# A change to a kernel

A Trainium2 kernel in raw Bass. Each change is traced through the code before it is run; then its result is given, and at the end why.

## The inputs

From the reference program:

~~~python
kernel_name = 'mk_conv_seq_d2_conv_nchw512_r4_e050a8'
~~~

The reference program's inputs, by name, type and shape:

~~~text
x: float32 [2, 128, 32, 32]
L0_conv_bn1_g: float32 [128]
L0_conv_bn1_b: float32 [128]
L0_conv_bn2_g: float32 [128]
L0_conv_bn2_b: float32 [128]
L0_conv_qw: float32 [8, 16, 16]
L0_conv_kw: float32 [8, 16, 16]
L0_conv_vw: float32 [8, 16, 16]
L0_conv_out_w: float32 [128, 128]
L0_conv_out_b: float32 [128]
L0_conv_off_dw_w: float32 [16, 1, 6, 6]
L0_conv_off_dw_b: float32 [16]
L0_conv_off_pw_w: float32 [2, 16]
L0_conv_cpb_w1: float32 [2, 32]
L0_conv_cpb_b1: float32 [32]
L0_conv_cpb_w2: float32 [32, 32]
L0_conv_cpb_b2: float32 [32]
L0_conv_cpb_w3: float32 [32, 1]
L0_conv_cpb_b3: float32 [1]
L0_conv_mlp_w1: float32 [512, 128]
L0_conv_mlp_b1: float32 [512]
L0_conv_mlp_w2: float32 [128, 512]
L0_conv_mlp_b2: float32 [128]
L1_conv_bn1_g: float32 [128]
L1_conv_bn1_b: float32 [128]
L1_conv_bn2_g: float32 [128]
L1_conv_bn2_b: float32 [128]
L1_conv_qw: float32 [8, 16, 16]
L1_conv_kw: float32 [8, 16, 16]
L1_conv_vw: float32 [8, 16, 16]
L1_conv_out_w: float32 [128, 128]
L1_conv_out_b: float32 [128]
L1_conv_off_dw_w: float32 [16, 1, 6, 6]
L1_conv_off_dw_b: float32 [16]
L1_conv_off_pw_w: float32 [2, 16]
L1_conv_cpb_w1: float32 [2, 32]
L1_conv_cpb_b1: float32 [32]
L1_conv_cpb_w2: float32 [32, 32]
L1_conv_cpb_b2: float32 [32]
L1_conv_cpb_w3: float32 [32, 1]
L1_conv_cpb_b3: float32 [1]
L1_conv_mlp_w1: float32 [512, 128]
L1_conv_mlp_b1: float32 [512]
L1_conv_mlp_w2: float32 [128, 512]
L1_conv_mlp_b2: float32 [128]
~~~

## The kernel

This version passes the check below. Parts that the changes do not touch are left out, as marked.

~~~python
from contextlib import ExitStack
import numpy as np
import concourse.bass as bass
from concourse import mybir
F32 = mybir.dt.float32
F32R = mybir.dt.float32r
BF16 = mybir.dt.bfloat16
ALU = mybir.AluOpType
ACT = mybir.ActivationFunctionType
AX_X = mybir.AxisListType.X
LAYERS, B, C, H, W = 2, 2, 128, 32, 32
G, DH = 8, 16
HW = H * W
KS, DF = 6, 4
HD = WD = 8
NKV = HD * WD
HID = 32
FF = 4 * C
OFF_SCALE = 4.0
EPS = 1e-05
PAD = H + 2
SEGS = LAYERS * B
PAIRS = G // 2
UNITS = SEGS * PAIRS
ROWS = CT = 4
STRIDES = 8
PHASES = 2 * UNITS
UNIT_STEPS = 2 * STRIDES
SEG_STEPS = PAIRS * UNIT_STEPS
ALL_STEPS = SEGS * SEG_STEPS
HALF = HW // 2
CHUNKS = HW // 128
MLP_PARTS = FF // 128
UPS = MLP_PARTS // 2
H1_BUFS = 3
H2_BUFS = 2
RING = 3
PRODUCTS = ((0, 0), (0, 1), (0, 2), (1, 0), (1, 1), (2, 0))
FY_ROWS = len(PRODUCTS) * CT
BIAS_ROWS = (FY_ROWS, FY_ROWS + 1, FY_ROWS + 2)
VEC = ["bn1_g", "bn1_b", "bn2_g", "bn2_b", "out_b", "mlp_b2", "dw_b", "w1x", "w1y", "b1", "b3"]
# ... lines 42 to 47 left out
WCOLS = _at
MLP_AT = COLS["mlp_w1"][0]
EARLY = COLS["qw"][1]
CONST, _at = {}, 0
for _name, _n in [("ident", 128), ("gridq", W), ("gridkv", 2), ("neg_x", 1), ("neg_y", CHUNKS), ("ones", 32), ("own", 2),
                  ("part", 3), ("is_bias", 1), ("own_key", 128)]:
    CONST[_name] = (_at, _at + _n)
    _at += _n
CCOLS = _at
BEFORE_SLOTS = {
# ... lines 58 to 68 left out
AFTER_SLOTS = {
# ... lines 70 to 73 left out
SOFTMAX_SLOTS = {("pe", "scores_t"): 2, ("dve", "score_max"): 4, ("pool", "widen_max"): 3,
                 ("pe", "max_off"): 4, ("act", "exp"): 4}
TERMS_SLOT = 12
PROLOGUE = {
# ... lines 78 to 82 left out
LATE_SLOTS = {("dve", "hat_products", 0): 2, ("dve", "hat_products", 1): 2,
              ("pe", "sample", 0): 3, ("dve", "sample_out", 0): 4, ("pe", "keys_values", 0): 5,
              ("act", "keys_values_out", 0): 5}
LAST = 2 * SEGS - 1
PART = HALF // 2
TAIL_SLOTS = {
# ... lines 89 to 94 left out
QK_STRIDE = 6
def plan():
    at = {e: {} for e in ("pe", "act", "dve", "pool")}
    parts = {}
    for (engine, stage, part) in list(BEFORE_SLOTS) + list(AFTER_SLOTS):
        parts[engine, stage] = max(parts.get((engine, stage), 0), part + 1)
    def put(engine, step, stage, n):
        at[engine].setdefault(step, []).append((stage, n))
# ... lines 103 to 121 left out
    for seg in range(1, SEGS):
# ... lines 123 to 125 left out
PLAN = plan()
LAST_STEP = max(max(at) for at in PLAN.values())
RELEASES = {"up_last": MLP_PARTS, "spread": 2, "keys_values": 5, "attend": 2, "mlp_up": 2}
RING_STAGES = ("u_rows", "q", "image_t", "offset", "spread", "sample", "keys_values", "scores_t", "attend",
               "project", "mlp_up", "mlp_down", "up_last")
def ring():
    free = list(range(RING))
    place, filled, emptied = {}, [0] * RING, [0] * RING
    def fill(stage, n):
        pair = free.pop(0)
        before = emptied[pair]
        filled[pair] += 1
        emptied[pair] += RELEASES.get(stage, 1)
        place[stage, n] = (pair, filled[pair], before, emptied[pair])
        return pair
    second = None
    for step in range(-1, LAST_STEP + 1):
        first = fill("z", 2 * step) if 0 <= step < ALL_STEPS else None
        behind, second = second, fill("z", 2 * step + 1) if 0 <= step < ALL_STEPS else None
        free += [pair for pair in (behind, first) if pair is not None]
        for stage, n in PLAN["pe"].get(step, []):
            if (stage, n) == ("attend", LAST):
# ... lines 148 to 153 left out
PLACE = ring()
def build(nc, x_in, consts, weights, x_out, features_dram, fy_dram, reciprocals_dram):
    with ExitStack() as ctx:
        def sb(name, shape, dt=F32):
            return ctx.enter_context(nc.sbuf_tensor(name, shape, dt))
        def ps(name, n):
            return ctx.enter_context(nc.psum_tensor(name, [128, n], F32))
        def sem(name):
            return ctx.enter_context(nc.semaphore(name))
        const = sb("const", [128, CCOLS])
        wts = [sb(f"wts{l}", [128, WCOLS]) for l in range(LAYERS)]
        x = [sb(f"x{b}", [128, HW]) for b in range(B)]
        scale = sb("scale", [128, LAYERS, 2])
        work = sb("work", [128, HW])
        xn = xn2 = attended = work
        qpad = [sb(f"qpad{p}", [128, PAD, PAD]) for p in range(2)]
        image_t = sb("image_t", [128, CHUNKS, C])
        conv_prod = sb("conv_prod", [128, NKV, KS * KS])
        conv = sb("conv", [128, NKV])
        conv_act = sb("conv_act", [128, NKV])
        tanh = sb("tanh", [128, 2, PAIRS])
        coord = sb("coord", [128, 4, 2 * PAIRS])
        pos = sb("pos", [128, 2 * PAIRS, W])
        pos_log = pos_abs = sb("pos_abs", [128, 2 * PAIRS, W])
        feat = pos_sign = sb("pos_sign", [128, 2 * PAIRS, W])
        fy_part = [sb(f"fy_part{s}", [128, PAIRS, W], BF16) for s in range(3)]
        fy_rest = sb("fy_rest", [128, PAIRS, W])
        hat_x = sb("hat_x", [128, 512])
        big = sb("big", [128, MLP_PARTS * HW])
        mlp_h = big[:].rearrange("p (c n) -> p c n", n=HW)
        hat_y = big[:].rearrange("p (k n) -> p k n", k=CHUNKS)
        bilinear = hat_y
        att_sum = sb("att_sum", [128, HW])
        att_den = sb("att_den", [128, HW])
        packed_sums = sb("packed_sums", [128, G * HALF // 128])
        key_y = work[:, 0:512]
        sampled = sb("sampled", [128, 2, NKV])
        keys_t = [sb(f"keys_t{p}", [128, PAIRS, 128]) for p in range(2)]
        values = [sb(f"values{p}", [128, C]) for p in range(2)]
        hxy = [sb(f"hxy{p}", [128, 2, CT, STRIDES, W]) for p in range(2)]
        hx, hy = [hxy[p][:, 0] for p in range(2)], [hxy[p][:, 1] for p in range(2)]
        fy = [sb(f"fy{p}", [128, STRIDES, PAIRS, H], BF16) for p in range(2)]
        h1 = [sb(f"h1_{k}", [128, CT, HALF]) for k in range(H1_BUFS)]
        h2 = [[sb(f"h2_{j}{k}", [128, ROWS // 2, HALF]) for k in range(H2_BUFS)] for j in range(2)]
        w1y_of_key = sb("w1y_of_key", [128, 128])
        u_full = sb("u_full", [128, 128])
        u_rest = sb("u_rest", [128, 128])
        u_part = [sb(f"u_part{s}", [128, 128], BF16) for s in range(3)]
        u_rows = [sb(f"u_rows{l}", [128, 128], BF16) for l in range(LAYERS)]
        neg_max = [sb(f"neg_max{k}", [128, CHUNKS]) for k in range(2)]
        neg_max_wide = sb("neg_max_wide", [128, CHUNKS, NKV], F32R)
        ident_r = sb("ident_r", [128, 128], F32R)
        probs = sb("probs", [128, PAIRS, HW])
        pairs = [ps(f"pair{k}", HW) for k in range(RING)]
        scores = [ps(f"scores{k}", HALF) for k in range(2)]
        const_loaded = sem("const_loaded")
        x_loaded = [sem(f"x_loaded{b}") for b in range(B)]
        early_loaded = [sem(f"early_loaded{l}") for l in range(LAYERS)]
        late_loaded = [sem(f"late_loaded{l}") for l in range(LAYERS)]
        setup_done = sem("setup_done")
        borders_zeroed = sem("borders_zeroed")
        ones_set = sem("ones_set")
        ones_stored = sem("ones_stored")
        xn_ready = sem("xn_ready")
        conv_multiplied = [sem(f"conv_multiplied{k}") for k in range(2)]
        conv_ready = sem("conv_ready")
        gelu_ready = sem("gelu_ready")
        pos_ready = sem("pos_ready")
        logs_ready = sem("logs_ready")
        feat_ready = sem("feat_ready")
        feat_stored = sem("feat_stored")
        fy_ready = sem("fy_ready")
        fy_stored = sem("fy_stored")
        hats_ready = sem("hats_ready")
        hat_x_ready = sem("hat_x_ready")
        bilinear_ready = [sem(f"bilinear_ready{k}") for k in range(2)]
        distances_ready = sem("distances_ready")
        feat_loaded = [sem(f"feat_loaded{p}") for p in range(2)]
        fy_loaded = sem("fy_loaded")
        terms_ready = sem("terms_ready")
        w1y_ready = sem("w1y_ready")
        u_ready = sem("u_ready")
        pair_filled = [sem(f"pair_filled{k}") for k in range(RING)]
        pair_emptied = [sem(f"pair_emptied{k}") for k in range(RING)]
        h1_ready = sem("h1_ready")
        h1_used = sem("h1_used")
        bias_added = sem("bias_added")
        qk_added = sem("qk_added")
        scores_copied = sem("scores_copied")
        max_widened = sem("max_widened")
        max_taken_off = sem("max_taken_off")
        exp_ready = sem("exp_ready")
        sums_packed = sem("sums_packed")
        reciprocal_ready = sem("reciprocal_ready")
        reciprocals_stored = sem("reciprocals_stored")
        reciprocals_spread = sem("reciprocals_spread")
        attended_ready = sem("attended_ready")
        x1_ready = sem("x1_ready")
        xn2_ready = sem("xn2_ready")
        last_sums_ready = sem("last_sums_ready")
        last_inverted = sem("last_inverted")
        last_projected = sem("last_projected")
        last_xn2_ready = sem("last_xn2_ready")
        last_up = sem("last_up")
        last_down = sem("last_down")
        last_out_ready = sem("last_out_ready")
        out_stored = sem("out_stored")
        dve_order = sem("dve_order")
        act_order = sem("act_order")
        def w(l, name):
            a, b = COLS[name]
            return wts[l][:, a:b]
        def cst(name):
            a, b = CONST[name]
            return const[:, a:b]
        def bank(h):
            return slice(HALF * h, HALF * (h + 1))
        def last(part):
            return slice(HALF + PART * part, HALF + PART * (part + 1))
        def part_of(part):
            return slice(PART * part, PART * (part + 1))
        def pair_of(stage, n):
            return pairs[PLACE[stage, n][0]]
        def wait_filled(engine, stage, n):
            pair, filled, _, _ = PLACE[stage, n]
            engine.wait_ge(pair_filled[pair], filled)
        def wait_emptied(engine, stage, n):
            pair, _, _, emptied = PLACE[stage, n]
            engine.wait_ge(pair_emptied[pair], emptied)
        def conv_product(engine, seg, oy):
            q = qpad[seg % 2][:]
            taps = w(seg // B, "dw_w").rearrange("p (a k) -> p a k", a=1).broadcast_to([128, WD, KS * KS])\
                .rearrange("p o (a b) -> p o a b", a=KS)
            window = bass.AP(tensor=q.tensor, offset=q.offset + DF * oy * PAD,
                             ap=[q.ap[0], [DF, WD], [PAD, KS], [1, KS]])
            out = conv_prod[:, WD * oy:WD * (oy + 1)].rearrange("p o (a b) -> p o a b", a=KS)
            return engine.tensor_tensor(out, window, taps, ALU.mult)
        block = ctx.enter_context(nc.Block())
        @block.sync
        def _(sp):
# ... lines 294 to 307 left out
            def store_features(seg):
                sp.wait_ge(feat_ready, seg + 1)
                sp.dma_start(features_dram[seg].rearrange("c u k q -> k (c u) q"), feat[:]).then_inc(feat_stored, 16)
            def store_fy(seg, parts):
                for k, (part, _) in enumerate(PRODUCTS):
                    if part in parts:
                        sp.wait_ge(fy_ready, 3 * seg + part + 1)
                        sp.dma_start(fy_dram[seg, k], fy_part[part][:].rearrange("p u q -> p (u q)")).then_inc(fy_stored, 16)
# ... lines 316 to 329 left out
            def load_fy(seg):
                sp.wait_ge(fy_stored, 16 * len(PRODUCTS) * (seg + 1))
                sp.wait_ge(ones_stored, 16)
                if seg >= 2:
                    wait_filled(sp, "z", 2 * SEG_STEPS * (seg - 1) - 1)
                n = STRIDES * PAIRS * H
                f = fy_dram[seg]
                for r in range(ROWS):
                    src = bass.AP(tensor=f.tensor, offset=f.offset + CT * n * r, ap=[[ROWS * CT * n, 8], [n, CT], [1, n]])
                    sp.dma_start(fy[seg % 2][32 * r:32 * (r + 1)].rearrange("p t u q -> p (t u q)"), src)\
                        .then_inc(fy_loaded, 16)
            def store_out(half):
                b, h = half // 2 % B, half % 2
                wait_emptied(sp, "mlp_down", half)
                sp.dma_start(x_out[b][:, bank(h)], x[b][:, bank(h)]).then_inc(out_stored, 16)
# ... lines 345 to 374 left out
            sp.wait_ge(out_stored, 16 * (2 * B + 1))
        @block.gpsimd
        def _(pool):
            def widen_max(phase):
                wait_emptied(pool, "scores_t", phase)
                if phase:
                    pool.wait_ge(max_taken_off, phase)
                pool.tensor_copy(neg_max_wide[:], neg_max[phase % 2][:].unsqueeze(2).broadcast_to([128, CHUNKS, NKV]))\
                    .then_inc(max_widened, 1)
            stages = {"widen_max": widen_max}
            for p in range(2):
                pool.memset(qpad[p][:], 0.0).then_inc(borders_zeroed, 1)
            pool.memset(fy[0][:], 1.0).then_inc(ones_set, 1)
            for g in range(LAST_STEP + 1):
                for name, n in PLAN["pool"].get(g, []):
                    stages[name](n)
        @block.scalar
        def _(act):
            def relu2(g, j):
                wait_filled(act, "z", 2 * g + j)
                if g >= H2_BUFS:
                    act.wait_ge(bias_added, g - H2_BUFS + 1 + j)
                emptied("z", 2 * g + j, act.activation(h2[j][g % H2_BUFS][:].rearrange("p r n -> p (r n)"),
                                                       pair_of("z", 2 * g + j)[:], ACT.Relu))
            def copy_scores(phase):
                unit, h = phase // 2, phase % 2
                seg = unit // PAIRS
                act.wait_ge(bias_added, STRIDES * (phase + 1) + 1)
                act.wait_ge(qk_added, phase + 1)
                if seg:
                    wait_filled(act, "attend", 2 * (seg - 1) + h)
                act.activation(probs[:, unit % PAIRS, bank(h)], scores[phase % 2][:], ACT.Identity, bias=w(seg // B, "b3"))\
                    .then_inc(scores_copied, 1)
            def ordered(ins):
                ordered.n += 1
                ins.then_inc(act_order, 1)
                act.wait_ge(act_order, ordered.n)
            ordered.n = 0
            def emptied(stage, n, ins):
                ins.then_inc(pair_emptied[PLACE[stage, n][0]], 1)
            def q_out(seg):
                if seg < 2:
                    act.wait_ge(borders_zeroed, 2)
                wait_filled(act, "q", seg)
                inner = qpad[seg % 2][:, 1:H + 1, 1:W + 1]
                emptied("q", seg, act.activation(inner, pair_of("q", seg)[:].rearrange("p (y x) -> p y x", y=H), ACT.Copy))
            def image_t_out(seg):
                wait_filled(act, "image_t", seg)
                emptied("image_t", seg, act.activation(image_t[:].rearrange("p k c -> p (k c)"), pair_of("image_t", seg)[:],
                                                       ACT.Copy))
            def conv_gelu(seg):
                act.wait_ge(conv_ready, 2 * (seg + 1))
                act.activation(conv_act[:], conv[:], ACT.Gelu, bias=w(seg // B, "dw_b")).then_inc(gelu_ready, 1)
            def offset_tanh(seg):
                wait_filled(act, "offset", seg)
                emptied("offset", seg, act.activation(tanh[:].rearrange("p c u -> p (c u)"),
                                                      pair_of("offset", seg)[:, 0:2 * PAIRS], ACT.Tanh))
            def features(seg):
                act.wait_ge(pos_ready, seg + 1)
                ordered(act.activation(pos_abs[:], pos[:], ACT.Abs))
                if seg:
                    act.wait_ge(feat_stored, 16 * seg)
                    act.wait_ge(fy_ready, 3 * seg)
                act.activation(pos_sign[:], pos[:], ACT.Sign).then_inc(logs_ready, 1)
                act.activation(pos_log[:], pos_abs[:], ACT.Ln, bias=1.0).then_inc(logs_ready, 1)
            def spread_out(seg):
                wait_filled(act, "spread", seg)
                here = pair_of("spread", seg)
                emptied("spread", seg, act.activation(hat_x[:], here[:, bank(0)], ACT.Abs, bias=cst("neg_x")))
                emptied("spread", seg, act.activation(key_y, here[:, bank(1)], ACT.Copy))
            def distances(n):
                wait_emptied(act, "spread", n // 4)
                for k in (2 * (n % 4), 2 * (n % 4) + 1):
                    act.activation(hat_y[:, k], key_y, ACT.Abs, bias=cst("neg_y")[:, k:k + 1]).then_inc(distances_ready, 1)
            def attend_out(half):
                wait_filled(act, "attend", half)
                here, h = pair_of("attend", half), half % 2
                emptied("attend", half, act.activation(att_den[:, bank(h)], here[:, bank(0)], ACT.Copy))
                emptied("attend", half, act.activation(att_sum[:, bank(h)], here[:, bank(1)], ACT.Copy))
            def keys_values_out(seg):
                wait_filled(act, "keys_values", seg)
                here = pair_of("keys_values", seg)
                for u in range(PAIRS):
                    rows = slice(32 * u, 32 * (u + 1))
                    emptied("keys_values", seg, act.activation(keys_t[seg % 2][rows, u], here[rows, 0:128], ACT.Copy,
                                                               scale=DH ** -0.5))
                emptied("keys_values", seg, act.activation(values[seg % 2][:], here[:, HALF:HALF + C], ACT.Copy))
            def exp(phase):
                unit, h = phase // 2, phase % 2
                act.wait_ge(max_taken_off, phase + 1)
                act.activation(probs[:, unit % PAIRS, bank(h)], scores[phase % 2][:], ACT.Exp, bias=w(unit // PAIRS // B, "b3"))\
                    .then_inc(exp_ready, 1)
            def mlp_gelu(n):
                half, part = n // UPS, n % UPS
                wait_filled(act, "mlp_up", n)
                for k in range(2):
                    c = 2 * part + k
                    emptied("mlp_up", n, act.activation(mlp_h[:, c, bank(half % 2)], pair_of("mlp_up", n)[:, bank(k)], ACT.Gelu,
                                                        bias=w(half // 2 // B, "mlp_b1")[:, c:c + 1]))
            def gelu_last(part):
                for c in range(MLP_PARTS):
                    act.wait_ge(last_up, MLP_PARTS * part + c // 2 * 2 + 2)
                    emptied("up_last", part, act.activation(mlp_h[:, c, last(part)], pair_of("up_last", part)[:, PART * c:PART * (c + 1)],
                                                            ACT.Gelu, bias=w(LAYERS - 1, "mlp_b1")[:, c:c + 1]))
            stages = {"q_out": q_out, "gelu_last": gelu_last, "image_t_out": image_t_out, "conv_gelu": conv_gelu,
                      "offset_tanh": offset_tanh, "features": features, "spread_out": spread_out,
                      "distances": distances, "attend_out": attend_out,
                      "keys_values_out": keys_values_out, "exp": exp,
                      "mlp_gelu": mlp_gelu}
            act.wait_ge(setup_done, 1)
            ordered(act.activation(conv_act[:, 0:1], keys_t[0][:, 0, 0:1], ACT.Gelu))
            act.wait_ge(const_loaded, 16)
            act.wait_ge(early_loaded[0], 16)
            for name, n in PLAN["act"][-1]:
                stages[name](n)
            for g in range(LAST_STEP + 1):
                if g == SEG_STEPS // 2:
                    act.wait_ge(early_loaded[1], 16)
                if 1 <= g <= ALL_STEPS:
                    relu2(g - 1, 1)
                if g < ALL_STEPS:
                    relu2(g, 0)
                if g > STRIDES and g % STRIDES == 1 and g <= ALL_STEPS + 1:
                    copy_scores(g // STRIDES - 1)
                for name, n in PLAN["act"].get(g, []):
                    stages[name](n)
        @block.vector
        def _(dve):
            def ordered(ins):
                ordered.n += 1
                ins.then_inc(dve_order, 1)
                dve.wait_ge(dve_order, ordered.n)
            ordered.n = 0
            def emptied(stage, n, ins):
                ins.then_inc(pair_emptied[PLACE[stage, n][0]], 1)
            def first_layer(g):
                unit, h, t = g // UNIT_STEPS, g // STRIDES % 2, g % STRIDES
                if g >= H1_BUFS:
                    dve.wait_ge(h1_used, g - H1_BUFS + 1)
                if g % UNIT_STEPS == 0:
                    dve.wait_ge(terms_ready, 2 * (unit + 1))
                ys = slice(H // 2 * h, H // 2 * (h + 1))
                dve.tensor_tensor(h1[g % H1_BUFS][:].rearrange("p c (y x) -> p c y x", x=W),
                                  hx[unit % 2][:, :, t].unsqueeze(2).broadcast_to([128, CT, H // 2, W]),
                                  hy[unit % 2][:, :, t, ys].unsqueeze(3).broadcast_to([128, CT, H // 2, W]), ALU.max)\
                    .then_inc(h1_ready, 1)
            def norm1(seg):
                l, b = seg // B, seg % B
                if seg < B:
                    dve.wait_ge(x_loaded[b], 16)
                else:
                    for h in range(2):
                        wait_emptied(dve, "mlp_down", 2 * (seg - B) + h)
                if seg:
                    dve.wait_ge(distances_ready, CHUNKS * seg)
                dve.tensor_scalar(xn[:], x[b][:], scale[:, l, 0:1], w(l, "bn1_b"), ALU.mult, ALU.add)\
                    .then_inc(xn_ready, 1)
            def conv_products(n):
                seg, part = n // 2, n % 2
                wait_emptied(dve, "q", seg)
                for oy in range(HD // 2 * part, HD // 2 * (part + 1)):
                    conv_product(dve, seg, oy).then_inc(conv_multiplied[part], 1)
            def conv_sum(n):
                seg, part = n // 2, n % 2
                dve.wait_ge(conv_multiplied[part], HD // 2 * (seg + 1))
                if seg >= 1:
                    dve.wait_ge(gelu_ready, seg)
                s = slice(NKV // 2 * part, NKV // 2 * (part + 1))
                dve.tensor_reduce(conv[:, s], conv_prod[:, s], AX_X, ALU.add).then_inc(conv_ready, 1)
            def positions(seg):
                wait_emptied(dve, "offset", seg)
                if seg >= 1:
                    wait_filled(dve, "spread", seg - 1)
                    dve.wait_ge(logs_ready, 2 * seg)
                for xy in range(2):
                    ordered(dve.tensor_scalar(coord[:, 0, PAIRS * xy:PAIRS * (xy + 1)], tanh[:, xy], OFF_SCALE,
                                              cst("gridkv")[:, xy:xy + 1], ALU.mult, ALU.add))
                ordered(dve.tensor_scalar(coord[:, 1], coord[:, 0], 2.0, 1.0 / (HD - 1), ALU.mult, ALU.mult))
                ordered(dve.tensor_scalar(coord[:, 2], coord[:, 1], -1.0, None, ALU.add))
                ordered(dve.tensor_scalar(coord[:, 1], coord[:, 2], 1.0, W / 2.0, ALU.add, ALU.mult))
                ordered(dve.tensor_scalar(coord[:, 3], coord[:, 1], -0.5, None, ALU.add))
                dve.tensor_tensor(pos[:], cst("gridq").unsqueeze(1).broadcast_to([128, 2 * PAIRS, W]),
                                  coord[:, 2].unsqueeze(2).broadcast_to([128, 2 * PAIRS, W]), ALU.subtract)\
                    .then_inc(pos_ready, 1)
            def features_sign(seg):
                dve.wait_ge(logs_ready, 2 * (seg + 1))
                dve.tensor_tensor(feat[:], pos_sign[:], pos_log[:], ALU.mult).then_inc(feat_ready, 1)
                dve.wait_ge(feat_ready, seg + 1)
                if seg:
                    dve.wait_ge(fy_stored, 16 * len(PRODUCTS) * seg)
                y = feat[:, PAIRS:2 * PAIRS]
                dve.tensor_copy(fy_part[0][:], y).then_inc(fy_ready, 1)
                dve.wait_ge(fy_ready, 3 * seg + 1)
                ordered(dve.tensor_tensor(fy_rest[:], y, fy_part[0][:], ALU.subtract))
                dve.tensor_copy(fy_part[1][:], fy_rest[:]).then_inc(fy_ready, 1)
                dve.wait_ge(fy_ready, 3 * seg + 2)
                dve.tensor_tensor(fy_part[2][:], fy_rest[:], fy_part[1][:], ALU.subtract).then_inc(fy_ready, 1)
            def w1y_rows(l):
                dve.wait_ge(late_loaded[l], 16)
                if l:
                    wait_filled(dve, "u_rows", l - 1)
                dve.tensor_scalar(w1y_of_key[:], cst("own_key"), w(l, "w1y"), None, ALU.mult).then_inc(w1y_ready, 1)
            def fy_weights(l):
                wait_filled(dve, "u_rows", l)
                ins = dve.scalar_tensor_tensor(out=u_full[:], in0=w(l, "b2_row"), scalar=cst("is_bias"),
                                               in1=pair_of("u_rows", l)[:, 0:128], op0=ALU.mult, op1=ALU.add)
                emptied("u_rows", l, ins)
                wait_emptied(dve, "u_rows", l)
                ordered(dve.tensor_copy(u_part[0][:], u_full[:]))
                ordered(dve.tensor_tensor(u_rest[:], u_full[:], u_part[0][:], ALU.subtract))
                ordered(dve.tensor_copy(u_part[1][:], u_rest[:]))
                ordered(dve.tensor_tensor(u_part[2][:], u_rest[:], u_part[1][:], ALU.subtract))
                ordered(dve.tensor_scalar(u_full[:], u_part[0][:], cst("part")[:, 0:1], None, ALU.mult))
                ordered(dve.scalar_tensor_tensor(out=u_rest[:], in0=u_part[1][:], scalar=cst("part")[:, 1:2], in1=u_full[:],
                                                 op0=ALU.mult, op1=ALU.add))
                dve.scalar_tensor_tensor(out=u_rows[l][:], in0=u_part[2][:], scalar=cst("part")[:, 2:3], in1=u_rest[:],
                                         op0=ALU.mult, op1=ALU.add).then_inc(u_ready, 1)
                if l == 0:
                    w1y_rows(1)
            def hats(n):
                dve.wait_ge(distances_ready, CHUNKS // 2 * (n + 1))
                if n % 2 == 0:
                    dve.tensor_scalar(hat_x[:], hat_x[:], 1.0, 1.0, ALU.min, ALU.subtract).then_inc(hat_x_ready, 1)
                    dve.wait_ge(hat_x_ready, n // 2 + 1)
                y = hat_y[:, 4 * (n % 2):4 * (n % 2) + 4]
                dve.tensor_scalar(y, y, 1.0, 1.0, ALU.min, ALU.subtract).then_inc(hats_ready, 1)
            def hat_products(n):
                seg, part = n // 2, n % 2
                dve.wait_ge(hats_ready, 2 * seg + 1 + part)
                for k in range(CHUNKS // 2 * part, CHUNKS // 2 * (part + 1)):
                    dve.tensor_tensor(bilinear[:, k], hat_y[:, k], hat_x[:], ALU.mult).then_inc(bilinear_ready[part], 1)
            def sample_out(seg):
                wait_filled(dve, "sample", seg)
                if seg >= 1:
                    wait_filled(dve, "keys_values", seg - 1)
                emptied("sample", seg, dve.tensor_tensor(
                    sampled[:], pair_of("sample", seg)[:, 0:128].rearrange("p (h k) -> p h k", h=2),
                    cst("own").unsqueeze(2).broadcast_to([128, 2, NKV]), ALU.mult))
            def hidden_terms(unit):
                l, p = unit // PAIRS // B, unit % 2
                dve.wait_ge(feat_loaded[p], 16 * ROWS * (unit // 2 + 1))
                dve.tensor_scalar(hx[p], hx[p], w(l, "w1x"), w(l, "b1"), ALU.mult, ALU.add).then_inc(terms_ready, 1)
                dve.tensor_scalar(hy[p], hy[p], w(l, "w1y"), -1.0, ALU.mult, ALU.mult).then_inc(terms_ready, 1)
            def score_max(phase):
                wait_filled(dve, "scores_t", phase)
                if phase >= 2:
                    dve.wait_ge(max_widened, phase - 1)
                emptied("scores_t", phase, dve.tensor_reduce(
                    neg_max[phase % 2][:], pair_of("scores_t", phase)[:, 0:HALF].rearrange("p (n j) -> p n j", j=NKV), AX_X,
                    ALU.max, negate=True))
            def reciprocal(half):
                dve.wait_ge(sums_packed, 16 * (half + 1))
                dve.reciprocal(packed_sums[:], packed_sums[:]).then_inc(reciprocal_ready, 1)
            def divide(half):
                here = bank(half % 2)
                dve.wait_ge(reciprocals_spread, 16 * (half + 1))
                wait_emptied(dve, "attend", half)
                if half // 2 + 1 < SEGS:
                    dve.wait_ge(distances_ready, CHUNKS * (half // 2 + 2))
                dve.tensor_tensor(attended[:, here], att_sum[:, here], att_den[:, here], ALU.mult).then_inc(attended_ready, 1)
            def residual1(half):
                l, b, here = half // 2 // B, half // 2 % B, bank(half % 2)
                wait_filled(dve, "project", half)
                emptied("project", half, dve.scalar_tensor_tensor(
                    out=x[b][:, here], in0=pair_of("project", half)[:, 0:HALF], scalar=w(l, "out_b"), in1=x[b][:, here],
                    op0=ALU.add, op1=ALU.add))
                wait_emptied(dve, "project", half)
                dve.tensor_scalar(xn2[:, here], x[b][:, here], scale[:, l, 1:2], w(l, "bn2_b"), ALU.mult, ALU.add)\
                    .then_inc(xn2_ready, 1)
            def residual2(half):
                l, b, here = half // 2 // B, half // 2 % B, bank(half % 2)
                wait_filled(dve, "mlp_down", half)
                emptied("mlp_down", half, dve.scalar_tensor_tensor(
                    out=x[b][:, here], in0=pair_of("mlp_down", half)[:, 0:HALF], scalar=w(l, "mlp_b2"), in1=x[b][:, here],
                    op0=ALU.add, op1=ALU.add))
            def invert_last(part):
                here = pair_of("attend", LAST)
                dve.wait_ge(last_sums_ready, 1)
                dve.reciprocal(att_den[:, last(part)], here[:, part_of(part)]).then_inc(last_inverted, 1)
                dve.wait_ge(last_inverted, part + 1)
                wait_filled(dve, "attend", LAST)
                emptied("attend", LAST, dve.tensor_tensor(attended[:, last(part)], here[:, last(part)], att_den[:, last(part)],
                                                          ALU.mult))
            def residual1_last(part):
                dve.wait_ge(last_projected, part + 1)
                here = x[B - 1][:, last(part)]
                ordered(dve.scalar_tensor_tensor(out=here, in0=scores[part][:, 0:PART], scalar=w(LAYERS - 1, "out_b"),
                                                 in1=here, op0=ALU.add, op1=ALU.add))
                dve.tensor_scalar(xn2[:, last(part)], here, scale[:, LAYERS - 1, 1:2], w(LAYERS - 1, "bn2_b"), ALU.mult, ALU.add)\
                    .then_inc(last_xn2_ready, 1)
            def residual2_last(part):
                dve.wait_ge(last_down, part + 1)
                here = x[B - 1][:, last(part)]
                dve.scalar_tensor_tensor(out=here, in0=scores[part][:, 0:PART], scalar=w(LAYERS - 1, "mlp_b2"),
                                         in1=here, op0=ALU.add, op1=ALU.add).then_inc(last_out_ready, 1)
            def set_up(l):
                dve.wait_ge(early_loaded[l], 16)
                for k, name in ((0, "bn1_g"), (1, "bn2_g")):
                    ordered(dve.tensor_scalar(scale[:, l, k:k + 1], w(l, name), float(1.0 / np.sqrt(1.0 + EPS)), None,
                                              ALU.mult))
            stages = {"norm1": norm1, "conv_sum": conv_sum, "positions": positions, "fy_weights": fy_weights,
                      "features_sign": features_sign, "hats": hats, "w1y_rows": w1y_rows, "conv_products": conv_products,
# ... lines 677 to 679 left out
                      "residual1_last": residual1_last, "residual2_last": residual2_last}
            ordered(dve.memset(keys_t[0][:], 0.0))
            dve.memset(keys_t[1][:], 0.0).then_inc(setup_done, 1)
            dve.wait_ge(const_loaded, 16)
            ordered(dve.tensor_copy(ident_r[:], cst("ident")))
            set_up(0)
            for name, n in PLAN["dve"][-1]:
# ... lines 687 to 694 left out
        def _(pe):
            def key_rows(r):
                return slice(32 * r, 32 * (r + 1))
            def z_of(g, r):
                return pair_of("z", 2 * g + r // 2)[:, bank(r % 2)]
            def correction(g, r, **flags):
                unit, h, t = g // UNIT_STEPS, g // STRIDES % 2, g % STRIDES
                y = fy[unit // PAIRS % 2][key_rows(r), t, unit % PAIRS, H // 2 * h:H // 2 * (h + 1)]
                return pe.matmul(z_of(g, r), u_rows[unit // PAIRS // B][key_rows(r)],
                                 y.unsqueeze(2).broadcast_to([32, H // 2, W]), **flags)
            def corrections(g):
                if g:
                    correction(g - 1, 2, start=False, stop=True)
                    filled("z", 2 * (g - 1) + 1, correction(g - 1, 3, start=False, stop=True))
                if g < ALL_STEPS:
                    unit = g // UNIT_STEPS
                    if g % UNIT_STEPS == 0:
                        pe.wait_ge(fy_loaded, 16 * ROWS * (unit // PAIRS + 1))
                        pe.wait_ge(u_ready, unit // PAIRS // B + 1)
                    turn("z", 2 * g)
                    correction(g, 0, start=True, stop=False)
                    correction(g, 1, start=True, stop=False)
            def layer2(g):
                l = g // UNIT_STEPS // PAIRS // B
                turn("z", 2 * g + 1)
                pe.wait_ge(h1_ready, g + 1)
                for r in range(ROWS):
                    for c in range(CT):
                        ins = pe.matmul(z_of(g, r)[32 * c:32 * (c + 1)], w(l, "w2")[key_rows(r), key_rows(r)],
                                        h1[g % H1_BUFS][key_rows(r), c], start=r >= 2, stop=r < 2)
                    if r == 1:
                        filled("z", 2 * g, ins)
                ins.then_inc(h1_used, 1)
            def layer3(g):
                for step, rows in ((g - 1, (0, 1)), (g - 2, (2, 3))):
                    if not 0 <= step < ALL_STEPS:
                        continue
                    phase, t = step // STRIDES, step % STRIDES
                    l = step // (SEG_STEPS * B)
                    if t == 0 and phase >= 2:
                        pe.wait_ge(exp_ready, phase - 1)
                    wait_emptied(pe, "z", 2 * step + rows[0] // 2)
                    for r in rows:
                        ins = pe.matmul(scores[phase % 2][32 * r:32 * (r + 1)], w(l, "w3")[:, 32 * t:32 * (t + 1)],
                                        h2[rows[0] // 2][step % H2_BUFS][:, r % 2], start=t == 0, stop=t == STRIDES - 1,
                                        skip_group_check=True)
                ins.then_inc(bias_added, 1)
            def queries_keys(phase):
                unit, h = phase // 2, phase % 2
                seg, u = unit // PAIRS, unit % PAIRS
                wait_emptied(pe, "keys_values", seg)
                for c in range(CT):
                    k = slice(32 * c, 32 * (c + 1))
                    ins = pe.matmul(scores[phase % 2][k], keys_t[seg % 2][:, u, k],
                                    qpad[seg % 2][:, 1 + H // 2 * h:1 + H // 2 * (h + 1), 1:W + 1],
                                    start=False, stop=False, skip_group_check=True)
                ins.then_inc(qk_added, 1)
            def turn(stage, n):
                pair, _, before, _ = PLACE[stage, n]
                if before:
                    pe.wait_ge(pair_emptied[pair], before)
            def filled(stage, n, ins):
                ins.then_inc(pair_filled[PLACE[stage, n][0]], 1)
            def u_of_layer(l):
                pe.wait_ge(late_loaded[l], 16)
                pe.wait_ge(w1y_ready, l + 1)
                turn("u_rows", l)
                filled("u_rows", l, pe.matmul(pair_of("u_rows", l)[:, 0:128], w1y_of_key[:], w(l, "w2"), start=True, stop=True))
            def q(seg):
                pe.wait_ge(xn_ready, seg + 1)
                turn("q", seg)
                for h in range(2):
                    ins = pe.matmul(pair_of("q", seg)[:, bank(h)], w(seg // B, "qw"), xn[:, bank(h)], start=True, stop=True)
                filled("q", seg, ins)
            def image_transpose(seg):
                turn("image_t", seg)
                for k in range(CHUNKS):
                    s = slice(128 * k, 128 * (k + 1))
                    ins = pe.transpose(pair_of("image_t", seg)[:, s], xn[:, s], cst("ident"))
                filled("image_t", seg, ins)
            def offset(seg):
                pe.wait_ge(gelu_ready, seg + 1)
                turn("offset", seg)
                pw = w(seg // B, "pw").rearrange("p (h n) -> p h n", h=2)
                for h in range(2):
                    ins = pe.matmul(pair_of("offset", seg)[NKV * h:NKV * (h + 1), 0:2 * PAIRS], conv_act[:], pw[:, h],
                                    start=True, stop=True)
                filled("offset", seg, ins)
            def spread(seg):
                pe.wait_ge(pos_ready, seg + 1)
                turn("spread", seg)
                for n in range(2 * PAIRS):
                    ins = pe.matmul(pair_of("spread", seg)[:, 128 * n:128 * (n + 1)],
                                    coord[:, 3, n:n + 1].broadcast_to([128, 128]), cst("ident"), start=True, stop=True)
                filled("spread", seg, ins)
            def sample(seg):
                wait_emptied(pe, "image_t", seg)
                for k in range(2):
                    pe.wait_ge(bilinear_ready[k], 4 * (seg + 1))
                turn("sample", seg)
                for k in range(CHUNKS):
                    for u in range(PAIRS):
                        ins = pe.matmul(pair_of("sample", seg)[32 * u:32 * (u + 1), 0:128],
                                        image_t[:, k, 32 * u:32 * (u + 1)],
                                        bilinear[:, k, 128 * u:128 * (u + 1)], start=k == 0, stop=k == CHUNKS - 1)
                filled("sample", seg, ins)
            def keys_values(seg):
                wait_emptied(pe, "sample", seg)
                turn("keys_values", seg)
                s = sampled[:].rearrange("p h k -> p (h k)")
                here = pair_of("keys_values", seg)
                pe.matmul(here[:, 0:128], w(seg // B, "kw"), s, start=True, stop=True)
                filled("keys_values", seg, pe.matmul(here[:, HALF:HALF + C], s, w(seg // B, "vw"), start=True, stop=True))
            def scores_transpose(phase):
                unit, h = phase // 2, phase % 2
                pe.wait_ge(scores_copied, phase + 1)
                turn("scores_t", phase)
                for k in range(CHUNKS // 2):
                    s = slice(128 * k, 128 * (k + 1))
                    ins = pe.transpose(pair_of("scores_t", phase)[:, s], probs[:, unit % PAIRS, bank(h)][:, s], cst("ident"))
                filled("scores_t", phase, ins)
            def max_off(phase):
                pe.wait_ge(max_widened, phase + 1)
                for k in range(CHUNKS // 2):
                    ins = pe.matmul(scores[phase % 2][:, 128 * k:128 * (k + 1)],
                                    neg_max_wide[:, 2 * k:2 * (k + 1)].rearrange("p n j -> p (n j)"),
                                    ident_r[:], start=False, stop=True, skip_group_check=True)
                ins.then_inc(max_taken_off, 1)
            def attend(half):
                seg, h = half // 2, half % 2
                pe.wait_ge(exp_ready, 2 * PAIRS * (seg + 1) - 1 + h)
                turn("attend", half)
                for k, of in enumerate((lambda u: cst("ones"), lambda u: values[seg % 2][:, 32 * u:32 * (u + 1)])):
                    for u in range(PAIRS):
                        ins = pe.matmul(pair_of("attend", half)[32 * u:32 * (u + 1), bank(k)], of(u),
                                        probs[:, u, bank(h)], start=True, stop=True)
                    if half == LAST and k == 0:
                        ins.then_inc(last_sums_ready, 1)
                filled("attend", half, ins)
            def project(half):
                pe.wait_ge(attended_ready, half + 1)
                turn("project", half)
                filled("project", half, pe.matmul(pair_of("project", half)[:, 0:HALF], w(half // 2 // B, "out_w"),
                                                  attended[:, bank(half % 2)], start=True, stop=True))
            def mlp_up(n):
                half, part = n // UPS, n % UPS
                pe.wait_ge(xn2_ready, half + 1)
                turn("mlp_up", n)
                for k in range(2):
                    c = 2 * part + k
                    ins = pe.matmul(pair_of("mlp_up", n)[:, bank(k)], w(half // 2 // B, "mlp_w1")[:, 128 * c:128 * (c + 1)],
                                    xn2[:, bank(half % 2)], start=True, stop=True)
                filled("mlp_up", n, ins)
            def mlp_down(half):
                turn("mlp_down", half)
                for part in range(UPS):
                    wait_emptied(pe, "mlp_up", UPS * half + part)
                for c in range(MLP_PARTS):
                    ins = pe.matmul(pair_of("mlp_down", half)[:, 0:HALF], w(half // 2 // B, "mlp_w2")[:, 128 * c:128 * (c + 1)],
                                    mlp_h[:, c, bank(half % 2)], start=c == 0, stop=c == MLP_PARTS - 1)
                filled("mlp_down", half, ins)
            def project_last(part):
                pair, _, _, emptied = PLACE["attend", LAST]
                pe.wait_ge(pair_emptied[pair], emptied - 1 + part)
                pe.wait_ge(exp_ready, PHASES - 1 + part)
                pe.matmul(scores[part][:, 0:PART], w(LAYERS - 1, "out_w"), attended[:, last(part)], start=True, stop=True,
                          skip_group_check=True).then_inc(last_projected, 1)
            def up_last(part):
                pe.wait_ge(last_xn2_ready, part + 1)
                turn("up_last", part)
                for c in range(MLP_PARTS):
                    pe.matmul(pair_of("up_last", part)[:, PART * c:PART * (c + 1)], w(LAYERS - 1, "mlp_w1")[:, 128 * c:128 * (c + 1)],
                              xn2[:, last(part)], start=True, stop=True, skip_group_check=True).then_inc(last_up, 1)
            def down_last(part):
                pair, _, _, emptied = PLACE["up_last", part]
                for c in range(MLP_PARTS):
                    pe.wait_ge(pair_emptied[pair], emptied - MLP_PARTS + 1 + c)
                    ins = pe.matmul(scores[part][:, 0:PART], w(LAYERS - 1, "mlp_w2")[:, 128 * c:128 * (c + 1)],
                                    mlp_h[:, c, last(part)], start=c == 0, stop=c == MLP_PARTS - 1, skip_group_check=True)
                ins.then_inc(last_down, 1)
# ... lines 875 to 896 left out
def lay_out_weights(get):
    out = np.zeros((128, WCOLS), np.float32)
    def put(name, a):
        lo, hi = COLS[name]
        out[:, lo:hi] = np.reshape(a, (128, hi - lo))
    for name in ("bn1_g", "bn1_b", "bn2_g", "bn2_b", "out_b", "mlp_b2"):
        put(name, get(name))
    put("dw_b", np.tile(get("off_dw_b"), G))
    put("w1x", np.tile(get("cpb_w1")[0], ROWS))
    put("w1y", np.tile(get("cpb_w1")[1], ROWS))
    put("b1", np.tile(get("cpb_b1"), ROWS))
    put("b2_row", np.broadcast_to(np.tile(get("cpb_b2"), CT), (128, 128)))
    put("b3", np.tile(get("cpb_b3"), 128))
    put("mlp_b1", get("mlp_b1").reshape(MLP_PARTS, 128).T)
    put("dw_w", np.tile(get("off_dw_w").reshape(DH, KS * KS), (G, 1)))
# ... lines 912 to 933 left out
def constants():
    out = np.zeros((128, CCOLS), np.float32)
    p = np.arange(128)
    def put(name, a):
        lo, hi = CONST[name]
        out[:, lo:hi] = a
# ... lines 940 to 942 left out
    put("gridkv", np.stack([p % NKV % WD, p % NKV // WD], 1))
    put("neg_x", -(p % W)[:, None])
    put("neg_y", -4 * np.arange(CHUNKS)[None, :] - (p // W)[:, None])
    put("ones", p[:, None] // NKV == np.arange(32)[None, :] // DH)
    put("own", (p // DH % 2)[:, None] == np.arange(2)[None, :])
    row = p % 32
    of = np.full(32, -1)
    for k, (_, t) in enumerate(PRODUCTS):
        of[CT * k:CT * (k + 1)] = t
    for t, k in enumerate(BIAS_ROWS):
        of[k] = t
    put("part", of[row][:, None] == np.arange(3)[None, :])
    put("is_bias", ((row >= BIAS_ROWS[0]) & (row <= BIAS_ROWS[-1]))[:, None])
    put("own_key", (row < FY_ROWS)[None, :] & (row % CT == (p // HID)[:, None]))
    return out
def kernel(**inputs):
# ... lines 959 to 966 left out
    args = [nc.dram_tensor(n, a.shape, F32, kind="ExternalInput").ap() for n, a in arrays.items()]
    out = nc.dram_tensor("out_dram", (B, C, HW), F32, kind="ExternalOutput").ap()
    features = nc.dram_tensor("features_dram", (SEGS, 2, PAIRS, 2 * NKV, W), F32, kind="Internal").ap()
    fy_rows = nc.dram_tensor("fy_dram", (SEGS, 8, 128, PAIRS * H), BF16, kind="Internal").ap()
    reciprocals = nc.dram_tensor("reciprocals_dram", (2 * SEGS, G, HALF), F32, kind="Internal").ap()
# ... lines 972 to 975 left out
~~~

## The check

Each version is built for the chip and then run in the instruction-level simulator with its race detector on. The run must end, and the outputs must be finite and agree with the reference within bounds. A version can fail by a data race, a semaphore race, a deadlock, NaN or inf, wrong values, a read of memory that it has not written, or a refusal by the build. The simulator fills memory that was never written with NaN and refuses most reads of bytes that still belong to an earlier tile. The race detector takes semaphore waits and drains, with what follows from them, as order. Queue order serves between TensorE's matmuls and transposes, except in the row-tile case below; on another engine it does not order a compute instruction's write after an earlier compute instruction's read, whatever the distance. It also counts as data races, when nothing orders them, two engines on one PSUM bank and 32-partition quadrant, reads included; two matmuls from different row tiles of one tiling mode into one bank and quadrant; and two Pool instructions in which different Q7 cores both read or both write the same 16 partitions, the cores being counted from each operand's start partition. A wait on an engine's compute instruction covers its earlier compute instructions. Most reads of SBUF or PSUM bytes last written under another tensor's name are refused, padding included.

## Change 1, to the kernel above

~~~diff
--- before.py
+++ after.py
@@ -219,6 +219,8 @@
         conv_ready = sem("conv_ready")
         gelu_ready = sem("gelu_ready")
         pos_ready = sem("pos_ready")
+        coord_ready = sem("coord_ready")
+        first_abs_ready = sem("first_abs_ready")
         logs_ready = sem("logs_ready")
         feat_ready = sem("feat_ready")
         feat_stored = sem("feat_stored")
@@ -430,12 +432,15 @@
                 emptied("offset", seg, act.activation(tanh[:].rearrange("p c u -> p (c u)"),
                                                       pair_of("offset", seg)[:, 0:2 * PAIRS], ACT.Tanh))
             def features(seg):
-                act.wait_ge(pos_ready, seg + 1)
-                ordered(act.activation(pos_abs[:], pos[:], ACT.Abs))
                 if seg:
+                    act.wait_ge(pos_ready, seg + 1)
+                    ordered(act.activation(pos_abs[:], pos[:], ACT.Abs))
                     act.wait_ge(feat_stored, 16 * seg)
                     act.wait_ge(fy_ready, 3 * seg)
-                act.activation(pos_sign[:], pos[:], ACT.Sign).then_inc(logs_ready, 1)
+                    act.activation(pos_sign[:], pos[:], ACT.Sign).then_inc(logs_ready, 1)
+                else:
+                    ordered(act.activation(conv_act[:, 0:1], cst("ones")[:, 0:1], ACT.Ln))
+                    act.wait_ge(first_abs_ready, 1)
                 act.activation(pos_log[:], pos_abs[:], ACT.Ln, bias=1.0).then_inc(logs_ready, 1)
             def spread_out(seg):
                 wait_filled(act, "spread", seg)
@@ -551,14 +556,23 @@
                                               cst("gridkv")[:, xy:xy + 1], ALU.mult, ALU.add))
                 ordered(dve.tensor_scalar(coord[:, 1], coord[:, 0], 2.0, 1.0 / (HD - 1), ALU.mult, ALU.mult))
                 ordered(dve.tensor_scalar(coord[:, 2], coord[:, 1], -1.0, None, ALU.add))
-                ordered(dve.tensor_scalar(coord[:, 1], coord[:, 2], 1.0, W / 2.0, ALU.add, ALU.mult))
-                ordered(dve.tensor_scalar(coord[:, 3], coord[:, 1], -0.5, None, ALU.add))
                 dve.tensor_tensor(pos[:], cst("gridq").unsqueeze(1).broadcast_to([128, 2 * PAIRS, W]),
                                   coord[:, 2].unsqueeze(2).broadcast_to([128, 2 * PAIRS, W]), ALU.subtract)\
                     .then_inc(pos_ready, 1)
+                if seg == 0:
+                    dve.wait_ge(pos_ready, 1)
+                    dve.scalar_tensor_tensor(out=pos_abs[:], in0=pos[:], scalar=-1.0, in1=pos[:], op0=ALU.mult, op1=ALU.max)\
+                        .then_inc(first_abs_ready, 1)
+                    dve.tensor_scalar(pos_sign[:], pos[:], 0.0, 2.0, ALU.is_ge, ALU.mult).then_inc(logs_ready, 1)
+                ordered(dve.tensor_scalar(coord[:, 1], coord[:, 2], 1.0, W / 2.0, ALU.add, ALU.mult))
+                dve.tensor_scalar(coord[:, 3], coord[:, 1], -0.5, None, ALU.add).then_inc(coord_ready, 1)
             def features_sign(seg):
                 dve.wait_ge(logs_ready, 2 * (seg + 1))
-                dve.tensor_tensor(feat[:], pos_sign[:], pos_log[:], ALU.mult).then_inc(feat_ready, 1)
+                if seg:
+                    dve.tensor_tensor(feat[:], pos_sign[:], pos_log[:], ALU.mult).then_inc(feat_ready, 1)
+                else:
+                    dve.scalar_tensor_tensor(out=feat[:], in0=pos_sign[:], scalar=-1.0, in1=pos_log[:], op0=ALU.add, op1=ALU.mult)\
+                        .then_inc(feat_ready, 1)
                 dve.wait_ge(feat_ready, seg + 1)
                 if seg:
                     dve.wait_ge(fy_stored, 16 * len(PRODUCTS) * seg)
@@ -781,7 +795,7 @@
                                     start=True, stop=True)
                 filled("offset", seg, ins)
             def spread(seg):
-                pe.wait_ge(pos_ready, seg + 1)
+                pe.wait_ge(coord_ready, seg + 1)
                 turn("spread", seg)
                 for n in range(2 * PAIRS):
                     ins = pe.matmul(pair_of("spread", seg)[:, 128 * n:128 * (n + 1)],
~~~

### Trace

1. The hunks, in order.
 - Two new semaphores, `coord_ready` and `first_abs_ready`.
 - `features` (ScalarE): for seg 0 the Abs and Sign go. In their place come an Ln of `cst("ones")[:, 0:1]` into `conv_act[:, 0:1]` and a wait on `first_abs_ready`. For seg ≥ 1 the old body stays. The final Ln of `pos_abs` is common.
 - `positions` (VectorE): `pos` is now computed before `coord[:, 1]` and `coord[:, 3]`. Seg 0 gains an abs into `pos_abs` and a 0/2 mask into `pos_sign`. The `coord[:, 3]` instruction increments `coord_ready`.
 - `features_sign`: seg 0 uses (mask − 1)·log.
 - `spread` (TensorE): waits `coord_ready` instead of `pos_ready`.

2. Semaphore counts. `coord_ready` gets one increment per seg, and `spread(seg)` waits seg + 1, so values 1, 2, 3, 4 match. `first_abs_ready` gets one increment and one wait of 1. `logs_ready` at seg 0 gets +1 from VectorE's mask and +1 from ScalarE's Ln, making 2. At seg 1 it gets +2 from ScalarE, making 4, and at seg 3 it reaches 8. The waits `2 * (seg + 1)` and `2 * seg` match those totals.

3. Can seg 1's `logs_ready` increments satisfy seg 0's wait for 2? Seg 1's Sign waits `pos_ready` at 2. That increment comes from `positions(1)`, which first waits `logs_ready` ≥ 2. Both seg 0 increments have therefore landed before any from seg 1 exists.

4. Does `spread` still see complete coordinates? `spread` reads `coord[:, 3, n:n + 1]`, written by the instruction that carries `.then_inc(coord_ready, 1)`. Its source `coord[:, 1]` is wrapped in `ordered`, so it has landed. In the next seg, `positions` writes `coord` only after `wait_filled(dve, "spread", seg - 1)`, which follows `coord_ready`. The read of `coord[:, 1]` by the unwrapped last instruction is covered by that chain too.

5. `coord[:, 2]` is read by the `pos` subtraction and later by `coord[:, 1]`. Its next write is in `positions(seg + 1)`, after the spread wait, which covers earlier VectorE instructions as well. Nothing stays open there.

6. Seg 0's new VectorE pair. `dve.wait_ge(pos_ready, 1)` stands before the abs, so `pos` has landed. The Trainium skill's VectorE page warns that the DRAIN does not make a same-engine read-after-write safe; this wait supplies the order. The mask also reads `pos`, under the same wait, and the two outputs are different tensors. All operands start at partition 0, so no cross-quadrant pair of inputs arises. Immediate scalars −1.0, 0.0 and 2.0 in SBUF instructions are ordinary forms.

7. `pos_log` is `pos_abs`. ScalarE's Ln at seg 0 reads and writes that buffer after `act.wait_ge(first_abs_ready, 1)`, so the abs has landed. `feat` is `pos_sign`. `features_sign(0)` waits `logs_ready` at 2, covering the mask and the Ln. It then writes `feat` in place over the mask, with the same shape and step.

8. Values at seg 0. abs = max(−pos, pos). The mask 2 or 0, minus 1, gives +1 or −1. At pos = 0 the sign becomes +1 rather than 0, but ln(0 + 1) = 0, so the product is still 0.

9. Seg 1 on ScalarE: Abs writes `pos_abs` after `pos_ready` 2. VectorE issues that after `features_sign(0)` has waited on `feat_ready`, assuming the plan's order, which is partly left out but already demanded by the previous code. Sign still waits `feat_stored` 16 and `fy_ready` 3. `pos` is rewritten by `positions(1)` only after `logs_ready` 2, which covers the mask's read of `pos` and the earlier abs.

10. Could the dummy Ln into `conv_act` race with TensorE's read in `offset(0)`? It no longer waits `pos_ready` first. `PLAN["act"]` is partly left out, but `positions(0)` waits `wait_emptied(dve, "offset", seg)`, which `offset_tanh(0)` supplies. The old `features(0)` blocked until `positions(0)`, so a passing version must run `offset_tanh(0)` before `features(0)` on ScalarE. `offset_tanh` begins with `wait_filled(act, "offset", seg)`, so the matmul has finished reading `conv_act`. This same order means the new wait on `first_abs_ready` cannot deadlock.

11. Afterwards `conv_gelu(1)` rewrites all of `conv_act`; the dummy is wrapped in `ordered`, so the write after write has order. `offset(1)` waits `gelu_ready` at 2. The dummy's bytes are never consumed.

12. Is the dummy's source legal data? `const` is loaded: ScalarE executes `act.wait_ge(const_loaded, 16)` before the `-1` stages. Its contents are `put("ones", p[:, None] // NKV == np.arange(32)[None, :] // DH)`. Despite the name, the block is not all ones. Column 0 has `0 // 16` = 0 on the right, and with NKV = 64 the left side is 0 for partitions 0–63 and 1 for 64–127. The column therefore holds 1.0 on partitions 0–63 and 0.0 on partitions 64–127.

13. The dummy call is `act.activation(conv_act[:, 0:1], cst("ones")[:, 0:1], ACT.Ln)`, with no bias. The real one has `bias=1.0`, which keeps its argument at least 1. So the dummy yields ln(1) = 0 on partitions 0–63 and ln(0) = −inf on partitions 64–127. The existing dummy Gelu reads zeros, where Gelu is finite; Ln is not. This happens on every run, in the prologue or wherever `features(0)` is placed.

14. Does it reach an output? By step 11 it does not: `conv_gelu(1)` overwrites the column before TensorE reads it again. The infinity exists only as an intermediate result, in 64 elements of `conv_act`. It counts as a failure if non-finite values on the way are caught, which the list of failure kinds names.

15. Weighing. Order, counts and values of the moved feature work close. The one certain defect is the warming Ln of a zero on partitions 64–127, which writes −inf on every schedule. Nothing earlier in the changed code fails. The forecast is a non-finite value on the way; the remaining doubt is that the value is dead and the outputs would otherwise be right.

Verdict before the run: it produces NaN or inf (chance of passing: 19 in 100).

### Result

The version produced NaN or inf.

~~~text
NonfiniteError: dt.float32@const_set+171:[[337, 128], [1, 1]]_acted has 64 nonfinite elements, 50%
~~~

## Trying a fix

Step 13 found this fault. The message's 64 nonfinite elements, 50% of a [128, 1] operand with row step 337, are the Ln of column 0 of `cst("ones")`, zero on partitions 64–127. A repair that keeps the warming Ln must give it a positive argument everywhere; `bias=1.0`, as in the real Ln, does so.

~~~diff
--- before.py
+++ after.py
@@ -440,5 +440,5 @@
                     act.activation(pos_sign[:], pos[:], ACT.Sign).then_inc(logs_ready, 1)
                 else:
-                    ordered(act.activation(conv_act[:, 0:1], cst("ones")[:, 0:1], ACT.Ln))
+                    ordered(act.activation(conv_act[:, 0:1], cst("ones")[:, 0:1], ACT.Ln, bias=1.0))
                     act.wait_ge(first_abs_ready, 1)
                 act.activation(pos_log[:], pos_abs[:], ACT.Ln, bias=1.0).then_inc(logs_ready, 1)
~~~

With the bias the argument is 2 on partitions 0–63 and 1 on 64–127, so the Ln gives ln 2 and 0, all finite. The result stays dead, and the same bias form is already used by the real Ln. No wait, count or space changes. The remaining risk is a race in the reordered feature work that the first failure hid; steps 2 to 11 find none. Chance of passing: 88 in 100.

The patched version passed the check.

The run confirms the cause: with `bias=1.0` alone the check passes, and the patched version was not run on a chip. The patch cures the fault and keeps every wait, the warming Ln and the moved feature work, so it gives up nothing. A source column positive on all partitions would also do, but `ones` has none: columns 0–15 are zero on partitions 64–127, columns 16–31 on 0–63.

## Why change 1 failed

The rule that decides the case comes from the check, which lists "NaN or inf" among the failures; the result shows that this covers a value on the way, not only an output. Before the change, the Ln in `features` read `pos_abs`, an absolute value, with `bias=1.0`, so its argument was at least 1.

On a chip the value would likely be harmless: column 0 of `conv_act` is overwritten by `conv_gelu(1)` before `offset(1)` reads it. That is read from the code; not run.

The trace in hindsight. The forecast was right. Steps 12 and 13 decided it, by evaluating the mask behind the name `ones`. Steps 9 to 11 lean on the plan, which is partly left out: step 11 takes it that ScalarE runs `features(0)` before `conv_gelu(1)`, which no printed line shows. Step 10 argues the order from the earlier passing version's waits rather than from the plan itself. The result settles step 15's doubt: this dead intermediate infinity, the activation's own result, does fail the check. The patched version differs only by the bias and passes, so the check found nothing against the reordering, counts and mask arithmetic in steps 2 to 11.

To carry over. When a dummy activation is added to warm a function, evaluate its input constant on every partition from the code that fills it, not from its name, and check that the function with the given bias is finite there.
